# A change to a kernel

A Trainium2 kernel in Tile for eight cores. Each change is traced through the code before it is run; then its result is given, and at the end why.

## The inputs

From the reference program:

~~~python
kernel_name = 'mk_flamingo_gated_d1_seqx_r8_b95adf'
~~~

The reference program's inputs, by name, type and shape, before any split over the cores:

~~~text
x: bfloat16 [8, 128, 256]
ctx_2048: bfloat16 [8, 128, 256]
g_xattn: bfloat16 [1]
g_ffn: bfloat16 [1]
L0_xattn_ssm_kernel: bfloat16 [16, 256]
L0_xattn_D: bfloat16 [16]
L0_ffn_w_gate_up: bfloat16 [2048, 256]
L0_ffn_w_proj: bfloat16 [256, 1024]
~~~

## The kernel

This version passes the check below.

~~~python
import concourse.bass as bass
import concourse.tile as tile
from concourse import mybir
AX = ("core_a", "core_b", "hbm")
F32 = mybir.dt.float32
BF = mybir.dt.bfloat16
U16 = mybir.dt.uint16
ALU = mybir.AluOpType
ACTF = mybir.ActivationFunctionType
ENG = mybir.EngineType
GROUPS = [list(range(8))]
def input_shard_spec():
    return {
        "x": (None, AX, None),
        "ctx_2048": (None, AX, None),
        "L0_xattn_ssm_kernel": (AX, None),
        "L0_xattn_D": (AX,),
        "L0_ffn_w_gate_up": (AX, None),
        "L0_ffn_w_proj": (None, AX),
    }
def sub_ap(t, ap):
    return bass.AP(t.tensor, t.offset, [list(t.ap[0])] + [list(a) for a in ap])
def kernel(tc, ins, outs):
    nc = tc.nc
    V, A, PE, G, SP = nc.vector, nc.scalar, nc.tensor, nc.gpsimd, nc.sync
    x, ctx = ins["x"], ins["ctx_2048"]
    ker, dvec = ins["L0_xattn_ssm_kernel"], ins["L0_xattn_D"]
    wgu, wp = ins["L0_ffn_w_gate_up"], ins["L0_ffn_w_proj"]
    out = outs[0]
    with (
        tc.sbuf_pool(name="sb", bufs=1) as sb,
        tc.psum_pool(name="ps", bufs=1) as ps,
        tc.tile_pool(name="dr", bufs=1, space=bass.MemoryType.DRAM) as dr,
        tc.manual_schedule(engines={ENG.DVE, ENG.Activation, ENG.PE, ENG.Pool, ENG.SP}),
    ):
        C = sb.tile([128, 256], BF, name="C")
        X = sb.tile([128, 256], BF, name="X")
        WA = sb.tile([128, 8, 64], BF, name="WA")
        WB = sb.tile([128, 4, 64], BF, name="WB")
        Tl = sb.tile([128, 2, 128], BF, name="Tl")
        Td = sb.tile([128, 2, 128], BF, name="Td")
        gt = sb.tile([128, 2], BF, name="gt")
        dt_ = sb.tile([128, 2], BF, name="dt_")
        zero = sb.tile([2, 128], BF, name="zero")
        ones = sb.tile([128, 256], BF, name="ones")
        half = sb.tile([128, 1], F32, name="half")
        tpad = dr.tile([2, 384], BF, name="tpad")
        E = sb.tile([128, 256], BF, name="E")
        I = sb.tile([128, 128], BF, name="I")
        J = sb.tile([128, 128], BF, name="J")
        Zd = sb.tile([128, 128], BF, name="Zd")
        Zo = sb.tile([128, 128], BF, name="Zo")
        V.memset(zero[:], 0.0)
        V.memset(ones[:], 1.0)
        A.dma_start(out=tpad[:, 128:384], in_=ker[:, :])
        A.preload_act_table_set("silu_and_others")
        SP.dma_start(out=C[:], in_=ctx[:, :, :].rearrange("b c l -> (b c) l"))
        SP.dma_start(
            out=WA[:].rearrange("p (t g) e -> p t (g e)", t=2), in_=wgu[:, :].rearrange("(t p) d -> p t d", t=2)
        )
        A.dma_start(out=X[:], in_=x[:, :, :].rearrange("b c l -> (b c) l"))
        G.dma_start(out=tpad[:, 0:128], in_=zero[:])
        k_ = ker[:, :]
        SP.dma_start(out=Tl[:], in_=bass.AP(k_.tensor, k_.offset + 1, [[1, 128], [256, 2], [1, 128]]))
        A.dma_start(
            out=WB[:].rearrange("p (t g) e -> p t (g e)", t=2), in_=wp[:, :].rearrange("(t p) d -> p t d", t=2)
        )
        tp = tpad[:, :]
        SP.dma_start(out=Td[:], in_=bass.AP(tp.tensor, tp.offset + 1, [[1, 128], [384, 2], [1, 128]]))
        SP.dma_start(out=gt[:, 0:1], in_=ins["g_xattn"][:].unsqueeze(0).partition_broadcast(128))
        SP.dma_start(out=dt_[:], in_=dvec[:].unsqueeze(0).partition_broadcast(128))
        SP.dma_start(out=gt[:, 1:2], in_=ins["g_ffn"][:].unsqueeze(0).partition_broadcast(128))
        V.memset(half[:], -0.5)
        V.memset(Zo[:], -1.0 / 256)
        G.affine_select(
            out=E[:], in_=ones[:], pattern=[[-8, 2], [-16, 8], [0, 2], [-1, 8]],
            compare_op=ALU.is_equal, fill=0.0, base=0, channel_multiplier=1,
        )
        G.affine_select(
            out=I[:], in_=ones[:, 0:128], pattern=[[-1, 128]],
            compare_op=ALU.is_equal, fill=0.0, base=0, channel_multiplier=1,
        )
        G.affine_select(
            out=J[:], in_=ones[:, 0:128], pattern=[[1, 128]],
            compare_op=ALU.is_equal, fill=0.0, base=-127, channel_multiplier=1,
        )
        V.tensor_scalar(Zd[:], I[:], -1.0 / 256, None, ALU.add)
        mineA = sb.tile([128, 512], BF, name="mineA")
        mineB = sb.tile([128, 256], BF, name="mineB")
        everyA = sb.tile([128, 8, 512], BF, name="everyA")
        everyB = sb.tile([128, 8, 256], BF, name="everyB")
        fin = sb.tile([128, 256], BF, name="fin")
        allo = sb.tile([128, 8, 256], BF, name="allo")
        col = tc.collective(replica_groups=GROUPS, shared_outs=[everyA[:], everyB[:], allo[:]], sems=3)
        cc = col.__enter__()
        kps = ps.tile([128, 2, 256], F32, name="kps", tag="k")
        kx = sb.tile([128, 2, 256], BF, name="kx")
        kv = [sb.tile([128, 16, 64], BF, name=f"kv{t}") for t in range(2)]
        Cr = sb.tile([128, 2, 128], BF, name="Cr")
        V.tensor_copy(Cr[:], sub_ap(C[:, 127:], [[128, 2], [-1, 128]]))
        for t in range(2):
            PE.matmul(kps[:, t, :], Cr[:, t, :], E[:], start=True, stop=True)
        A.copy(kx[:, 0, :], kps[:, 0, :])
        A.copy(kx[:, 1, :], kps[:, 1, :])
        def quant_scales(W, n, nm):
            asum = sb.tile([128, n], F32, name="asum" + nm)
            sc = sb.tile([128, n], BF, name="sc" + nm)
            thr = sb.tile([128, n], F32, name="thr" + nm)
            aw = sb.tile([128, n, 64], BF, name="aw" + nm)
            V.tensor_reduce(asum[:], W[:], mybir.AxisListType.X, ALU.add, apply_absolute_value=True)
            V.tensor_scalar(sc[:], asum[:], 1.0 / 64, 1e-8, ALU.mult, ALU.max)
            V.tensor_scalar(thr[:], sc[:], 0.501953125, None, ALU.mult)
            V.tensor_scalar(aw[:].bitcast(U16), W[:].bitcast(U16), 0x7FFF, None, ALU.bitwise_and)
            return sc, thr, aw
        def quant_sign(W, n, nm, sc):
            sg = sb.tile([128, n, 64], BF, name="sg" + nm)
            A.activation(sg[:], W[:], ACTF.Sign)
            G.tensor_tensor(sg[:], sg[:], sub_ap(sc[:], [[1, n], [0, 64]]), ALU.mult)
            return sg
        def quant_fin(n, nm, thr, aw, sg):
            mk = sb.tile([128, n, 64], BF, name="mk" + nm)
            wq = sb.tile([128, n, 64], BF, name="wq" + nm)
            V.tensor_tensor(mk[:], aw[:], sub_ap(thr[:].bitcast(BF)[:, 1:], [[2, n], [0, 64]]), ALU.is_gt)
            V.tensor_tensor(wq[:], mk[:], sg[:], ALU.mult)
            return wq
        scA, thrA, awA = quant_scales(WA, 8, "A")
        sgA = quant_sign(WA, 8, "A", scA)
        def make_kv(t):
            src = kx[:, t, :]
            V.tensor_tensor(
                sub_ap(kv[t][:, :, :], [[64, 16], [8, 8], [1, 8]]),
                sub_ap(src, [[16, 16], [1, 8], [1, 8]]),
                sub_ap(src, [[16, 16], [0, 8], [1, 8]]),
                ALU.mult,
            )
        st = sb.tile([128, 6], F32, name="st")
        mv = sb.tile([128, 2], F32, name="mv")
        rs = sb.tile([128, 1], F32, name="rs")
        nm = sb.tile([128, 1], F32, name="nm")
        Q = sb.tile([128, 256], BF, name="Q")
        Xc = sb.tile([128, 256], BF, name="Xc")
        V.bn_stats(st[:], X[:])
        V.bn_aggr(mv[:], st[:])
        V.tensor_scalar(rs[:], mv[:, 1:2], 1e-5, None, ALU.add)
        G.tensor_tensor(rs[:], rs[:], half[:], ALU.pow)
        make_kv(0)
        V.scalar_tensor_tensor(nm[:], mv[:, 0:1], -1.0, rs[:], ALU.mult, ALU.mult)
        A.activation(Q[:], X[:], ACTF.Identity, bias=nm[:], scale=rs[:])
        qps = ps.tile([128, 2, 256], F32, name="qps", tag="k")
        qx = sb.tile([128, 2, 256], BF, name="qx")
        wqA = quant_fin(8, "A", thrA, awA, sgA)
        wtA = ps.tile([128, 512], BF, name="wtA", tag="w")
        wqf = wqA[:].rearrange("p g e -> p (g e)")
        for t in range(2):
            for k in range(2):
                PE.transpose(
                    wtA[:, k * 256 + t * 128:k * 256 + t * 128 + 128],
                    wqf[:, t * 256 + k * 128:t * 256 + k * 128 + 128], I[:],
                )
        A.copy(mineA[:], wtA[:])
        incA = cc.remote_dma_broadcast_einops(everyA[:], mineA[:], remote_sem=cc.sems[0], repeat="R p f -> S p R f")
        for t in range(2):
            PE.matmul(qps[:, t, :], Q[:, t * 128:(t + 1) * 128], E[:], start=True, stop=True)
        th = sb.tile([128, 2], F32, name="th")
        A.activation(th[:], gt[:], ACTF.Tanh)
        make_kv(1)
        df = sb.tile([128, 2], F32, name="df")
        dj = sb.tile([128, 2, 128], BF, name="dj")
        V.tensor_copy(df[:], dt_[:])
        for h in range(2):
            V.tensor_scalar(dj[:, h, :], J[:], df[:, h:h + 1], None, ALU.mult)
        V.tensor_tensor(Td[:], Td[:], dj[:], ALU.add)
        P = [sb.tile([128, 8, 8, 2, 8], BF, name=f"P{lt}") for lt in range(2)]
        y = [[ps.tile([128, 512], F32, name=f"y{lt}{h}", tag=f"b{lt * 2 + h}") for h in range(2)] for lt in range(2)]
        ys = [sb.tile([128, 512], BF, name=f"ys{lt}") for lt in range(2)]
        def kvh(t, h):
            return kv[t][:, h * 8:(h + 1) * 8, :].rearrange("p b e -> p (b e)")
        for h in range(2):
            PE.matmul(y[1][h][:], Tl[:, h, :], kvh(0, h), start=True, stop=False)
        for h in range(2):
            PE.matmul(y[0][h][:], Td[:, h, :], kvh(0, h), start=True, stop=True)
        for h in range(2):
            PE.matmul(y[1][h][:], Td[:, h, :], kvh(1, h), start=False, stop=True)
        A.activation(qx[:, 0, :], qps[:, 0, :], ACTF.Identity, scale=th[:, 0:1])
        A.activation(qx[:, 1, :], qps[:, 1, :], ACTF.Identity, scale=th[:, 0:1])
        A.activation(Xc[:], X[:], ACTF.Identity, bias=mv[:, 0:1], scale=-1.0)
        xc = [ps.tile([128, 128], F32, name=f"xc{t}", tag=f"xc{t}") for t in range(2)]
        nI = sb.tile([128, 128], BF, name="nI")
        G.tensor_scalar(nI[:], I[:], -1.0, None, ALU.mult)
        for t in range(2):
            PE.matmul(xc[t][:], Xc[:, t * 128:(t + 1) * 128], nI[:], start=True, stop=False)
        for lt in range(2):
            A.copy(ys[lt][:], y[lt][1][:])
            for h in range(2):
                yy = y[lt][0] if h == 0 else ys[lt]
                V.tensor_tensor(
                    P[lt][:, :, :, h, :].rearrange("p s b j -> p b s j"),
                    sub_ap(yy[:], [[64, 8], [8, 8], [1, 8]]),
                    sub_ap(qx[:, lt, h * 128:], [[16, 8], [1, 8], [1, 8]]),
                    ALU.mult,
                )
                for s in range(8):
                    for t in range(2):
                        PE.matmul(
                            sub_ap(xc[t][:, h * 8:], [[16, 8], [1, 8]]),
                            (Zd if t == lt else Zo)[:], P[lt][:, s, :, h, :],
                            start=False, stop=(lt == 1 and h == 1 and s == 7),
                        )
        scB, thrB, awB = quant_scales(WB, 4, "B")
        sgB = quant_sign(WB, 4, "B", scB)
        wqB = quant_fin(4, "B", thrB, awB, sgB)
        wtB = ps.tile([128, 256], BF, name="wtB", tag="w")
        wqf = wqB[:].rearrange("p g e -> p (g e)")
        yT = [sb.tile([128, 128], BF, name=f"yT{t}") for t in range(2)]
        sq = [sb.tile([128, 128], BF, name=f"sq{t}") for t in range(2)]
        V.tensor_copy(yT[0][:], xc[0][:])
        A.copy(yT[1][:], xc[1][:])
        for t in range(2):
            A.activation(sq[t][:], xc[t][:], ACTF.Square, scale=1.0 / 16)
        for t in range(2):
            PE.transpose(wtB[:, t * 128:t * 128 + 128], wqf[:, t * 128:t * 128 + 128], I[:])
        V.tensor_copy(mineB[:], wtB[:])
        incB = cc.remote_dma_broadcast_einops(everyB[:], mineB[:], remote_sem=cc.sems[1], repeat="R p f -> S p R f")
        cc.wait_inc(cc.sems[0], incA, acquire=[everyA[:]])
        cc.wait_inc(cc.sems[1], incB, acquire=[everyB[:]])
        g_, u_ = [], []
        var = ps.tile([128, 1], F32, name="var", tag="w")
        rs2 = sb.tile([128, 1], F32, name="rs2")
        for hf in range(2):
            for up in range(2):
                b_ = ps.tile([128, 512], F32, name=f"gu{hf}{up}", tag=f"b{hf * 2 + up}")
                (u_ if up else g_).append(b_)
                for k in range(2):
                    r = up * 4 + hf * 2
                    PE.matmul(
                        b_[:], yT[k][:], everyA[:, r:r + 2, k * 256:(k + 1) * 256],
                        start=(k == 0), stop=(k == 1),
                    )
                if hf == 0 and up == 0:
                    for t in range(2):
                        PE.matmul(var[:], sq[t][:], ones[:, 0:1], start=(t == 0), stop=(t == 1))
                    V.tensor_scalar(rs2[:], var[:], 1e-5, None, ALU.add)
                    G.tensor_tensor(rs2[:], rs2[:], half[:], ALU.pow)
        xn = ps.tile([128, 256], F32, name="xn", tag="k")
        xs = sb.tile([128, 256], F32, name="xs")
        sil = [sb.tile([128, 512], BF, name=f"sil{i}") for i in range(2)]
        hh = [sb.tile([128, 512], BF, name=f"hh{i}") for i in range(2)]
        hs = sb.tile([128, 512], BF, name="hs")
        ss = sb.tile([128, 2], F32, name="ss")
        hT = [sb.tile([128, 512], BF, name=f"hT{i}") for i in range(2)]
        hTp = [ps.tile([128, 512], BF, name=f"hTp{i}", tag=f"xc{i}") for i in range(2)]
        o = ps.tile([128, 256], F32, name="o", tag="w")
        rr = sb.tile([128, 1], F32, name="rr")
        def natural(lt):
            ncol = slice(lt * 128, (lt + 1) * 128)
            PE.matmul(xn[:, ncol], I[:], X[:, ncol], start=True, stop=False)
            for s in range(8):
                PE.matmul(
                    xn[:, ncol], P[lt][:, s, :, :, :].rearrange("p b h j -> p (b h j)"), I[:],
                    start=False, stop=(s == 7),
                )
        def flip(i):
            for q in range(4):
                PE.transpose(hTp[i][:, q * 128:(q + 1) * 128], hh[i][:, q * 128:(q + 1) * 128], I[:])
        def proj(i):
            for q in range(4):
                PE.matmul(
                    o[:], hT[i][:, q * 128:(q + 1) * 128], everyB[:, i * 4 + q, :],
                    start=(i == 0 and q == 0), stop=(i == 1 and q == 3),
                )
        for i in range(2):
            A.activation(sil[i][:], g_[i][:], ACTF.Silu, scale=rs2[:])
        natural(0)
        natural(1)
        V.scalar_tensor_tensor(hh[0][:], u_[0][:], rs2[:], sil[0][:], ALU.mult, ALU.mult)
        flip(0)
        A.activation(hs[:], hh[0][:], ACTF.Square, accum_out=ss[:, 0:1])
        V.scalar_tensor_tensor(hh[1][:], u_[1][:], rs2[:], sil[1][:], ALU.mult, ALU.mult)
        V.tensor_copy(hT[0][:], hTp[0][:])
        A.copy(xs[:], xn[:])
        flip(1)
        proj(0)
        A.activation(hs[:], hh[1][:], ACTF.Square, accum_out=ss[:, 1:2])
        V.tensor_copy(hT[1][:], hTp[1][:])
        proj(1)
        V.tensor_tensor(rr[:], ss[:, 0:1], ss[:, 1:2], ALU.add)
        V.tensor_scalar(rr[:], rr[:], 1.0 / 1024, 1.1920929e-07, ALU.mult, ALU.add)
        G.tensor_tensor(rr[:], rr[:], half[:], ALU.pow)
        G.tensor_tensor(rr[:], rr[:], th[:, 1:2], ALU.mult)
        V.scalar_tensor_tensor(fin[:], o[:], rr[:], xs[:], ALU.mult, ALU.add)
        inc = cc.remote_dma_broadcast_einops(allo[:], fin[:], remote_sem=cc.sems[2], repeat="R p f -> S p R f")
        cc.wait_inc(cc.sems[2], inc, acquire=[allo[:]])
        col.__exit__(None, None, None)
        for b in range(8):
            eng = SP if b % 2 == 0 else A
            eng.dma_start(
                out=out[b, :, :].rearrange("(r q) l -> q r l", q=16), in_=allo[b * 16:(b + 1) * 16, :, :]
            )
~~~

## The check

Each version is built for the chip and then run in the instruction-level simulator with its race detector on. The run must end, and the outputs must be finite and agree with the reference within bounds. A version can fail by a data race, a semaphore race, a deadlock, NaN or inf, wrong values, a read of memory that it has not written, or a refusal by the build. The simulator fills memory that was never written with NaN and refuses most reads of bytes that still belong to an earlier tile. Tile gives a tile its slot at its first write; tiles of one tag take their slots in the order in which the code first writes them, while other ready work may be reordered; a deadlock over slots is found when the kernel is built.

## Change 1, to the kernel above

~~~diff
--- before.py
+++ after.py
@@ -39,7 +39,8 @@
         WB = sb.tile([128, 4, 64], BF, name="WB")
         Tl = sb.tile([128, 2, 128], BF, name="Tl")
         Td = sb.tile([128, 2, 128], BF, name="Td")
-        gt = sb.tile([128, 2], BF, name="gt")
+        gx = sb.tile([128, 1], BF, name="gx")
+        gf = sb.tile([128, 1], BF, name="gf")
         dt_ = sb.tile([128, 2], BF, name="dt_")
         zero = sb.tile([2, 128], BF, name="zero")
         ones = sb.tile([128, 256], BF, name="ones")
@@ -47,29 +48,30 @@
         tpad = dr.tile([2, 384], BF, name="tpad")
         E = sb.tile([128, 256], BF, name="E")
         I = sb.tile([128, 128], BF, name="I")
-        J = sb.tile([128, 128], BF, name="J")
+        nI = sb.tile([128, 128], BF, name="nI")
+        dj = sb.tile([128, 2, 128], BF, name="dj")
         Zd = sb.tile([128, 128], BF, name="Zd")
         Zo = sb.tile([128, 128], BF, name="Zo")
+        V.memset(ones[:], 1.0)
         V.memset(zero[:], 0.0)
-        V.memset(ones[:], 1.0)
-        A.dma_start(out=tpad[:, 128:384], in_=ker[:, :])
+        SP.dma_start(out=C[:], in_=ctx[:, :, :].rearrange("b c l -> (b c) l"))
+        A.dma_start(
+            out=WA[:].rearrange("p (t g) e -> p t (g e)", t=2), in_=wgu[:, :].rearrange("(t p) d -> p t d", t=2)
+        )
         A.preload_act_table_set("silu_and_others")
-        SP.dma_start(out=C[:], in_=ctx[:, :, :].rearrange("b c l -> (b c) l"))
-        SP.dma_start(
-            out=WA[:].rearrange("p (t g) e -> p t (g e)", t=2), in_=wgu[:, :].rearrange("(t p) d -> p t d", t=2)
-        )
-        A.dma_start(out=X[:], in_=x[:, :, :].rearrange("b c l -> (b c) l"))
+        SP.dma_start(out=X[:], in_=x[:, :, :].rearrange("b c l -> (b c) l"))
+        G.dma_start(out=tpad[:, 128:384], in_=ker[:, :])
         G.dma_start(out=tpad[:, 0:128], in_=zero[:])
         k_ = ker[:, :]
         SP.dma_start(out=Tl[:], in_=bass.AP(k_.tensor, k_.offset + 1, [[1, 128], [256, 2], [1, 128]]))
-        A.dma_start(
-            out=WB[:].rearrange("p (t g) e -> p t (g e)", t=2), in_=wp[:, :].rearrange("(t p) d -> p t d", t=2)
-        )
+        SP.dma_start(out=dt_[:], in_=dvec[:].unsqueeze(0).partition_broadcast(128))
         tp = tpad[:, :]
         SP.dma_start(out=Td[:], in_=bass.AP(tp.tensor, tp.offset + 1, [[1, 128], [384, 2], [1, 128]]))
-        SP.dma_start(out=gt[:, 0:1], in_=ins["g_xattn"][:].unsqueeze(0).partition_broadcast(128))
-        SP.dma_start(out=dt_[:], in_=dvec[:].unsqueeze(0).partition_broadcast(128))
-        SP.dma_start(out=gt[:, 1:2], in_=ins["g_ffn"][:].unsqueeze(0).partition_broadcast(128))
+        SP.dma_start(out=gx[:], in_=ins["g_xattn"][:].unsqueeze(0).partition_broadcast(128))
+        SP.dma_start(
+            out=WB[:].rearrange("p (t g) e -> p t (g e)", t=2), in_=wp[:, :].rearrange("(t p) d -> p t d", t=2)
+        )
+        SP.dma_start(out=gf[:], in_=ins["g_ffn"][:].unsqueeze(0).partition_broadcast(128))
         V.memset(half[:], -0.5)
         V.memset(Zo[:], -1.0 / 256)
         G.affine_select(
@@ -80,11 +82,8 @@
             out=I[:], in_=ones[:, 0:128], pattern=[[-1, 128]],
             compare_op=ALU.is_equal, fill=0.0, base=0, channel_multiplier=1,
         )
-        G.affine_select(
-            out=J[:], in_=ones[:, 0:128], pattern=[[1, 128]],
-            compare_op=ALU.is_equal, fill=0.0, base=-127, channel_multiplier=1,
-        )
         V.tensor_scalar(Zd[:], I[:], -1.0 / 256, None, ALU.add)
+        V.tensor_scalar(nI[:], I[:], -1.0, None, ALU.mult)
         mineA = sb.tile([128, 512], BF, name="mineA")
         mineB = sb.tile([128, 256], BF, name="mineB")
         everyA = sb.tile([128, 8, 512], BF, name="everyA")
@@ -93,104 +92,123 @@
         allo = sb.tile([128, 8, 256], BF, name="allo")
         col = tc.collective(replica_groups=GROUPS, shared_outs=[everyA[:], everyB[:], allo[:]], sems=3)
         cc = col.__enter__()
-        kps = ps.tile([128, 2, 256], F32, name="kps", tag="k")
-        kx = sb.tile([128, 2, 256], BF, name="kx")
+        G.affine_select(
+            out=dj[:], in_=sub_ap(dt_[:], [[1, 2], [0, 128]]), pattern=[[0, 2], [1, 128]],
+            compare_op=ALU.is_equal, fill=0.0, base=-127, channel_multiplier=1,
+        )
+        warm = ps.tile([128, 256], F32, name="warm", tag="b3")
+        def spin(n):
+            for _ in range(n):
+                PE.matmul(warm[:], ones[:, 0:128], ones[:], start=True, stop=True)
+        kps = [ps.tile([128, 256], F32, name=f"kps{t}", tag=["k", "w"][t]) for t in range(2)]
+        kx = [sb.tile([128, 256], BF, name=f"kx{t}") for t in range(2)]
         kv = [sb.tile([128, 16, 64], BF, name=f"kv{t}") for t in range(2)]
         Cr = sb.tile([128, 2, 128], BF, name="Cr")
         V.tensor_copy(Cr[:], sub_ap(C[:, 127:], [[128, 2], [-1, 128]]))
-        for t in range(2):
-            PE.matmul(kps[:, t, :], Cr[:, t, :], E[:], start=True, stop=True)
-        A.copy(kx[:, 0, :], kps[:, 0, :])
-        A.copy(kx[:, 1, :], kps[:, 1, :])
-        def quant_scales(W, n, nm):
-            asum = sb.tile([128, n], F32, name="asum" + nm)
-            sc = sb.tile([128, n], BF, name="sc" + nm)
-            thr = sb.tile([128, n], F32, name="thr" + nm)
-            aw = sb.tile([128, n, 64], BF, name="aw" + nm)
-            V.tensor_reduce(asum[:], W[:], mybir.AxisListType.X, ALU.add, apply_absolute_value=True)
-            V.tensor_scalar(sc[:], asum[:], 1.0 / 64, 1e-8, ALU.mult, ALU.max)
-            V.tensor_scalar(thr[:], sc[:], 0.501953125, None, ALU.mult)
-            V.tensor_scalar(aw[:].bitcast(U16), W[:].bitcast(U16), 0x7FFF, None, ALU.bitwise_and)
-            return sc, thr, aw
-        def quant_sign(W, n, nm, sc):
-            sg = sb.tile([128, n, 64], BF, name="sg" + nm)
-            A.activation(sg[:], W[:], ACTF.Sign)
-            G.tensor_tensor(sg[:], sg[:], sub_ap(sc[:], [[1, n], [0, 64]]), ALU.mult)
-            return sg
-        def quant_fin(n, nm, thr, aw, sg):
-            mk = sb.tile([128, n, 64], BF, name="mk" + nm)
-            wq = sb.tile([128, n, 64], BF, name="wq" + nm)
-            V.tensor_tensor(mk[:], aw[:], sub_ap(thr[:].bitcast(BF)[:, 1:], [[2, n], [0, 64]]), ALU.is_gt)
-            V.tensor_tensor(wq[:], mk[:], sg[:], ALU.mult)
-            return wq
-        scA, thrA, awA = quant_scales(WA, 8, "A")
-        sgA = quant_sign(WA, 8, "A", scA)
-        def make_kv(t):
-            src = kx[:, t, :]
-            V.tensor_tensor(
+        spin(9)
+        for t in range(2):
+            PE.matmul(kps[t][:], Cr[:, t, :], E[:], start=True, stop=True)
+        spin(7)
+        for t in range(2):
+            A.copy(kx[t][:], kps[t][:])
+        def make_kv(t, eng):
+            eng.tensor_tensor(
                 sub_ap(kv[t][:, :, :], [[64, 16], [8, 8], [1, 8]]),
-                sub_ap(src, [[16, 16], [1, 8], [1, 8]]),
-                sub_ap(src, [[16, 16], [0, 8], [1, 8]]),
+                sub_ap(kx[t][:], [[16, 16], [1, 8], [1, 8]]),
+                sub_ap(kx[t][:], [[16, 16], [0, 8], [1, 8]]),
                 ALU.mult,
             )
+        class Quant:
+            def __init__(self, W, n, tag):
+                self.W, self.n = W, n
+                self.asum = sb.tile([128, n], F32, name="asum" + tag)
+                self.sc = sb.tile([128, n, 2], BF, name="sc" + tag)
+                self.hs = sb.tile([128, n, 2], BF, name="hs" + tag)
+                self.aw = sb.tile([128, n, 64], BF, name="aw" + tag)
+                self.sg = sb.tile([128, n, 64], BF, name="sg" + tag)
+                self.mk = sb.tile([128, n, 64], BF, name="mk" + tag)
+                self.wq = sb.tile([128, n, 64], BF, name="wq" + tag)
+            def v4(self, t):
+                return t[:].rearrange("p n (a b) -> p n a b", b=2)
+            def pair(self, t):
+                return sub_ap(t[:], [[2, self.n], [0, 32], [1, 2]])
+            def reduce(self):
+                V.tensor_reduce(self.asum[:], self.W[:], mybir.AxisListType.X, ALU.add, apply_absolute_value=True)
+            def sign(self):
+                A.activation(self.sg[:], self.W[:], ACTF.Sign)
+            def scale(self):
+                V.tensor_scalar(
+                    self.sc[:], sub_ap(self.asum[:], [[1, self.n], [0, 2]]), 1.0 / 64, 1e-8, ALU.mult, ALU.max
+                )
+            def halfscale(self):
+                V.tensor_scalar(self.hs[:], self.sc[:], 0.5, None, ALU.mult)
+            def absolute(self):
+                V.tensor_scalar(self.aw[:].bitcast(U16), self.W[:].bitcast(U16), 0x7FFF, None, ALU.bitwise_and)
+            def finish(self):
+                V.tensor_tensor(self.v4(self.mk), self.v4(self.aw), self.pair(self.hs), ALU.is_gt)
+                V.tensor_tensor(self.v4(self.sg), self.v4(self.sg), self.pair(self.sc), ALU.mult)
+                V.tensor_tensor(self.wq[:], self.mk[:], self.sg[:], ALU.mult)
+                return self.wq[:].rearrange("p g e -> p (g e)")
+        qa, qb = Quant(WA, 8, "A"), Quant(WB, 4, "B")
         st = sb.tile([128, 6], F32, name="st")
         mv = sb.tile([128, 2], F32, name="mv")
+        ve = sb.tile([128, 1], F32, name="ve")
         rs = sb.tile([128, 1], F32, name="rs")
         nm = sb.tile([128, 1], F32, name="nm")
         Q = sb.tile([128, 256], BF, name="Q")
         Xc = sb.tile([128, 256], BF, name="Xc")
+        th = sb.tile([128, 2], F32, name="th")
+        qa.reduce()
+        qa.sign()
         V.bn_stats(st[:], X[:])
+        qa.scale()
         V.bn_aggr(mv[:], st[:])
-        V.tensor_scalar(rs[:], mv[:, 1:2], 1e-5, None, ALU.add)
-        G.tensor_tensor(rs[:], rs[:], half[:], ALU.pow)
-        make_kv(0)
+        qa.halfscale()
+        V.tensor_scalar(ve[:], mv[:, 1:2], 1e-5, None, ALU.add)
+        G.tensor_tensor(rs[:], ve[:], half[:], ALU.pow)
+        make_kv(1, G)
+        make_kv(0, V)
+        V.tensor_tensor(Td[:], Td[:], dj[:], ALU.add)
         V.scalar_tensor_tensor(nm[:], mv[:, 0:1], -1.0, rs[:], ALU.mult, ALU.mult)
+        A.activation(Xc[:], X[:], ACTF.Identity, bias=mv[:, 0:1], scale=-1.0)
+        A.activation(th[:, 0:1], gx[:], ACTF.Tanh)
         A.activation(Q[:], X[:], ACTF.Identity, bias=nm[:], scale=rs[:])
-        qps = ps.tile([128, 2, 256], F32, name="qps", tag="k")
-        qx = sb.tile([128, 2, 256], BF, name="qx")
-        wqA = quant_fin(8, "A", thrA, awA, sgA)
-        wtA = ps.tile([128, 512], BF, name="wtA", tag="w")
-        wqf = wqA[:].rearrange("p g e -> p (g e)")
-        for t in range(2):
-            for k in range(2):
-                PE.transpose(
-                    wtA[:, k * 256 + t * 128:k * 256 + t * 128 + 128],
-                    wqf[:, t * 256 + k * 128:t * 256 + k * 128 + 128], I[:],
-                )
-        A.copy(mineA[:], wtA[:])
-        incA = cc.remote_dma_broadcast_einops(everyA[:], mineA[:], remote_sem=cc.sems[0], repeat="R p f -> S p R f")
-        for t in range(2):
-            PE.matmul(qps[:, t, :], Q[:, t * 128:(t + 1) * 128], E[:], start=True, stop=True)
-        th = sb.tile([128, 2], F32, name="th")
-        A.activation(th[:], gt[:], ACTF.Tanh)
-        make_kv(1)
-        df = sb.tile([128, 2], F32, name="df")
-        dj = sb.tile([128, 2, 128], BF, name="dj")
-        V.tensor_copy(df[:], dt_[:])
-        for h in range(2):
-            V.tensor_scalar(dj[:, h, :], J[:], df[:, h:h + 1], None, ALU.mult)
-        V.tensor_tensor(Td[:], Td[:], dj[:], ALU.add)
+        qa.absolute()
+        wqf = qa.finish()
         P = [sb.tile([128, 8, 8, 2, 8], BF, name=f"P{lt}") for lt in range(2)]
         y = [[ps.tile([128, 512], F32, name=f"y{lt}{h}", tag=f"b{lt * 2 + h}") for h in range(2)] for lt in range(2)]
         ys = [sb.tile([128, 512], BF, name=f"ys{lt}") for lt in range(2)]
         def kvh(t, h):
             return kv[t][:, h * 8:(h + 1) * 8, :].rearrange("p b e -> p (b e)")
+        qps = ps.tile([128, 2, 256], F32, name="qps", tag="k")
+        qx = sb.tile([128, 2, 256], BF, name="qx")
+        wtA = ps.tile([128, 512], BF, name="wtA", tag="w")
+        xc = [ps.tile([128, 128], F32, name=f"xc{t}", tag=f"xc{t}") for t in range(2)]
+        for h in range(2):
+            PE.matmul(y[0][h][:], Td[:, h, :], kvh(0, h), start=True, stop=True)
+        A.copy(ys[0][:], y[0][1][:])
+        for t in range(2):
+            PE.matmul(qps[:, t, :], Q[:, t * 128:(t + 1) * 128], E[:], start=True, stop=True)
+        for t in range(2):
+            A.activation(qx[:, t, :], qps[:, t, :], ACTF.Identity, scale=th[:, 0:1])
         for h in range(2):
             PE.matmul(y[1][h][:], Tl[:, h, :], kvh(0, h), start=True, stop=False)
-        for h in range(2):
-            PE.matmul(y[0][h][:], Td[:, h, :], kvh(0, h), start=True, stop=True)
+        for t in range(2):
+            for k in range(2):
+                PE.transpose(
+                    wtA[:, k * 256 + t * 128:k * 256 + t * 128 + 128],
+                    wqf[:, t * 256 + k * 128:t * 256 + k * 128 + 128], I[:],
+                )
+        A.copy(mineA[:], wtA[:])
+        incA = cc.remote_dma_broadcast_einops(everyA[:], mineA[:], remote_sem=cc.sems[0], repeat="R p f -> S p R f")
+        for t in range(2):
+            PE.matmul(xc[t][:], Xc[:, t * 128:(t + 1) * 128], nI[:], start=True, stop=False)
         for h in range(2):
             PE.matmul(y[1][h][:], Td[:, h, :], kvh(1, h), start=False, stop=True)
-        A.activation(qx[:, 0, :], qps[:, 0, :], ACTF.Identity, scale=th[:, 0:1])
-        A.activation(qx[:, 1, :], qps[:, 1, :], ACTF.Identity, scale=th[:, 0:1])
-        A.activation(Xc[:], X[:], ACTF.Identity, bias=mv[:, 0:1], scale=-1.0)
-        xc = [ps.tile([128, 128], F32, name=f"xc{t}", tag=f"xc{t}") for t in range(2)]
-        nI = sb.tile([128, 128], BF, name="nI")
-        G.tensor_scalar(nI[:], I[:], -1.0, None, ALU.mult)
-        for t in range(2):
-            PE.matmul(xc[t][:], Xc[:, t * 128:(t + 1) * 128], nI[:], start=True, stop=False)
+        A.copy(ys[1][:], y[1][1][:])
+        qb.sign()
+        A.activation(th[:, 1:2], gf[:], ACTF.Tanh)
         for lt in range(2):
-            A.copy(ys[lt][:], y[lt][1][:])
             for h in range(2):
                 yy = y[lt][0] if h == 0 else ys[lt]
                 V.tensor_tensor(
@@ -206,47 +224,50 @@
                             (Zd if t == lt else Zo)[:], P[lt][:, s, :, h, :],
                             start=False, stop=(lt == 1 and h == 1 and s == 7),
                         )
-        scB, thrB, awB = quant_scales(WB, 4, "B")
-        sgB = quant_sign(WB, 4, "B", scB)
-        wqB = quant_fin(4, "B", thrB, awB, sgB)
+            if lt == 0:
+                qb.reduce()
+        qb.scale()
+        qb.absolute()
+        qb.halfscale()
+        wqf = qb.finish()
         wtB = ps.tile([128, 256], BF, name="wtB", tag="w")
-        wqf = wqB[:].rearrange("p g e -> p (g e)")
         yT = [sb.tile([128, 128], BF, name=f"yT{t}") for t in range(2)]
         sq = [sb.tile([128, 128], BF, name=f"sq{t}") for t in range(2)]
-        V.tensor_copy(yT[0][:], xc[0][:])
-        A.copy(yT[1][:], xc[1][:])
+        for t in range(2):
+            A.copy(yT[t][:], xc[t][:])
         for t in range(2):
             A.activation(sq[t][:], xc[t][:], ACTF.Square, scale=1.0 / 16)
+        cc.wait_inc(cc.sems[0], incA, acquire=[everyA[:]])
+        var = ps.tile([128, 1], F32, name="var", tag="k")
+        rs2 = sb.tile([128, 1], F32, name="rs2")
+        gu = [[ps.tile([128, 512], F32, name=f"gu{hf}{up}", tag=f"b{hf * 2 + up}") for up in range(2)] for hf in range(2)]
+        def gate_up(hf, up):
+            r = up * 4 + hf * 2
+            for k in range(2):
+                PE.matmul(
+                    gu[hf][up][:], yT[k][:], everyA[:, r:r + 2, k * 256:(k + 1) * 256],
+                    start=(k == 0), stop=(k == 1),
+                )
         for t in range(2):
             PE.transpose(wtB[:, t * 128:t * 128 + 128], wqf[:, t * 128:t * 128 + 128], I[:])
-        V.tensor_copy(mineB[:], wtB[:])
+        V.tensor_scalar(mineB[:], wtB[:], th[:, 1:2], None, ALU.mult)
+        gate_up(0, 0)
+        for t in range(2):
+            PE.matmul(var[:], sq[t][:], ones[:, 0:1], start=(t == 0), stop=(t == 1))
+        V.tensor_scalar(rs2[:], var[:], 1e-5, None, ALU.add)
+        G.tensor_tensor(rs2[:], rs2[:], half[:], ALU.pow)
         incB = cc.remote_dma_broadcast_einops(everyB[:], mineB[:], remote_sem=cc.sems[1], repeat="R p f -> S p R f")
-        cc.wait_inc(cc.sems[0], incA, acquire=[everyA[:]])
         cc.wait_inc(cc.sems[1], incB, acquire=[everyB[:]])
-        g_, u_ = [], []
-        var = ps.tile([128, 1], F32, name="var", tag="w")
-        rs2 = sb.tile([128, 1], F32, name="rs2")
-        for hf in range(2):
-            for up in range(2):
-                b_ = ps.tile([128, 512], F32, name=f"gu{hf}{up}", tag=f"b{hf * 2 + up}")
-                (u_ if up else g_).append(b_)
-                for k in range(2):
-                    r = up * 4 + hf * 2
-                    PE.matmul(
-                        b_[:], yT[k][:], everyA[:, r:r + 2, k * 256:(k + 1) * 256],
-                        start=(k == 0), stop=(k == 1),
-                    )
-                if hf == 0 and up == 0:
-                    for t in range(2):
-                        PE.matmul(var[:], sq[t][:], ones[:, 0:1], start=(t == 0), stop=(t == 1))
-                    V.tensor_scalar(rs2[:], var[:], 1e-5, None, ALU.add)
-                    G.tensor_tensor(rs2[:], rs2[:], half[:], ALU.pow)
+        gate_up(0, 1)
+        gate_up(1, 0)
+        gate_up(1, 1)
         xn = ps.tile([128, 256], F32, name="xn", tag="k")
         xs = sb.tile([128, 256], F32, name="xs")
-        sil = [sb.tile([128, 512], BF, name=f"sil{i}") for i in range(2)]
-        hh = [sb.tile([128, 512], BF, name=f"hh{i}") for i in range(2)]
-        hs = sb.tile([128, 512], BF, name="hs")
-        ss = sb.tile([128, 2], F32, name="ss")
+        sil = [sb.tile([128, 256], BF, name=f"sil{i}") for i in range(4)]
+        hh = [sb.tile([128, 256], BF, name=f"hh{i}") for i in range(4)]
+        hs = sb.tile([128, 256], BF, name="hs")
+        ss = sb.tile([128, 4], F32, name="ss")
+        sm = sb.tile([128, 2], F32, name="sm")
         hT = [sb.tile([128, 512], BF, name=f"hT{i}") for i in range(2)]
         hTp = [ps.tile([128, 512], BF, name=f"hTp{i}", tag=f"xc{i}") for i in range(2)]
         o = ps.tile([128, 256], F32, name="o", tag="w")
@@ -260,39 +281,50 @@
                     start=False, stop=(s == 7),
                 )
         def flip(i):
-            for q in range(4):
-                PE.transpose(hTp[i][:, q * 128:(q + 1) * 128], hh[i][:, q * 128:(q + 1) * 128], I[:])
+            for q in range(2):
+                PE.transpose(
+                    hTp[i // 2][:, (i % 2) * 256 + q * 128:(i % 2) * 256 + (q + 1) * 128],
+                    hh[i][:, q * 128:(q + 1) * 128], I[:],
+                )
         def proj(i):
             for q in range(4):
                 PE.matmul(
                     o[:], hT[i][:, q * 128:(q + 1) * 128], everyB[:, i * 4 + q, :],
                     start=(i == 0 and q == 0), stop=(i == 1 and q == 3),
                 )
-        for i in range(2):
-            A.activation(sil[i][:], g_[i][:], ACTF.Silu, scale=rs2[:])
+        def silu(i):
+            sl = slice((i % 2) * 256, (i % 2) * 256 + 256)
+            A.activation(sil[i][:], gu[i // 2][0][:, sl], ACTF.Silu, scale=rs2[:])
+        def glu(i):
+            sl = slice((i % 2) * 256, (i % 2) * 256 + 256)
+            V.scalar_tensor_tensor(hh[i][:], gu[i // 2][1][:, sl], rs2[:], sil[i][:], ALU.mult, ALU.mult)
+        def square(i):
+            A.activation(hs[:], hh[i][:], ACTF.Square, scale=1.0 / 32, accum_out=ss[:, i:i + 1])
         natural(0)
         natural(1)
-        V.scalar_tensor_tensor(hh[0][:], u_[0][:], rs2[:], sil[0][:], ALU.mult, ALU.mult)
+        for i in range(4):
+            silu(i)
+        for i in range(4):
+            glu(i)
+            if i == 2:
+                V.tensor_copy(hT[0][:], hTp[0][:])
+        A.copy(xs[:], xn[:])
+        for i in range(4):
+            square(i)
         flip(0)
-        A.activation(hs[:], hh[0][:], ACTF.Square, accum_out=ss[:, 0:1])
-        V.scalar_tensor_tensor(hh[1][:], u_[1][:], rs2[:], sil[1][:], ALU.mult, ALU.mult)
-        V.tensor_copy(hT[0][:], hTp[0][:])
-        A.copy(xs[:], xn[:])
         flip(1)
+        flip(2)
         proj(0)
-        A.activation(hs[:], hh[1][:], ACTF.Square, accum_out=ss[:, 1:2])
+        flip(3)
         V.tensor_copy(hT[1][:], hTp[1][:])
         proj(1)
-        V.tensor_tensor(rr[:], ss[:, 0:1], ss[:, 1:2], ALU.add)
-        V.tensor_scalar(rr[:], rr[:], 1.0 / 1024, 1.1920929e-07, ALU.mult, ALU.add)
-        G.tensor_tensor(rr[:], rr[:], half[:], ALU.pow)
-        G.tensor_tensor(rr[:], rr[:], th[:, 1:2], ALU.mult)
+        V.tensor_scalar(sm[:, 0:1], ss[:, 0:1], ss[:, 1:2], ss[:, 2:3], ALU.add, ALU.add)
+        V.tensor_scalar(sm[:, 1:2], sm[:, 0:1], ss[:, 3:4], 1.1920929e-07, ALU.add, ALU.add)
+        G.tensor_tensor(rr[:], sm[:, 1:2], half[:], ALU.pow)
         V.scalar_tensor_tensor(fin[:], o[:], rr[:], xs[:], ALU.mult, ALU.add)
-        inc = cc.remote_dma_broadcast_einops(allo[:], fin[:], remote_sem=cc.sems[2], repeat="R p f -> S p R f")
+        inc = cc.remote_dma_broadcast_einops(allo[:], fin[:], remote_sem=cc.sems[2], repeat="R (b q) l -> S (R q) b l", sizes={"q": 16})
         cc.wait_inc(cc.sems[2], inc, acquire=[allo[:]])
         col.__exit__(None, None, None)
-        for b in range(8):
-            eng = SP if b % 2 == 0 else A
-            eng.dma_start(
-                out=out[b, :, :].rearrange("(r q) l -> q r l", q=16), in_=allo[b * 16:(b + 1) * 16, :, :]
-            )
+        for half_, eng in ((0, SP), (1, A)):
+            bs = slice(half_ * 4, half_ * 4 + 4)
+            eng.dma_start(out=out[bs, :, :].rearrange("b p l -> p b l"), in_=allo[:, bs, :])
~~~

### Trace

1. The diff, hunk by hunk.
 - Setup: `gt` becomes `gx` and `gf`. `J` goes, and `nI` and `dj` are declared early. Input DMAs change queue and order.
 - Masks: the `J` select goes, and `V.tensor_scalar(Zd...)` is joined by `V.tensor_scalar(nI...)`.
 - After `col.__enter__`: `dj` comes from `affine_select` over `dt_`; `warm` (tag b3) and `spin` are new; `kps` splits over tags k and w; `kx` splits in two; `make_kv` takes an engine; class `Quant` replaces three functions.
 - Middle: LayerNorm, kv, y, qps, wtA, xc are reordered; `th` is written in two columns.
 - B side: `qb.*`, `wtB` (tag w), `mineB` scaled by `th[:, 1:2]`, `var` moved to tag k, `gu` and `gate_up`, and the wait on `sems[0]` placed before `incB`.
 - Tail: `sil`/`hh` become four quarters, `ss` [128,4], `sm`; `hTp` (tags xc0, xc1) and `hT` stay; `silu/glu/square/flip` are reordered.
 - Output: the broadcast gets a rearranged pattern and two output DMAs replace eight.

2. Setup names. `gx` is written by an SP DMA and read by `A.activation(th[:, 0:1], gx[:], ACTF.Tanh)`; `gf` is read by the second Tanh. `tpad` columns 0:128 come from `zero`, columns 128:384 from `ker`, both traced before `Td` reads it. For the select, `base=-127`, `pattern=[[0, 2], [1, 128]]`, `channel_multiplier=1` give p + j - 127: p=0 keeps j=127, p=64 keeps j=63, p=127 keeps j=0. Input `[[1, 2], [0, 128]]` gives `dt_[p, h]`. That equals the old J times D, in BF both ways. `dt_` is DMA-written before the select in the trace. Closed.

3. PSUM tags, bufs=1. k: `kps0`, `qps`, `var`, `xn`. w: `kps1`, `wtA`, `wtB`, `o`. b3: `warm`, `y11`, `gu11`. b0 to b2: `y` then `gu`. xc0/xc1: `xc` then `hTp`. That is eight tags at one 2 KiB bank each, so eight banks.
 Can an earlier tile block? `kps[1]` is read by `A.copy(kx[1])` before `wtA` in the code; `warm` has only PE writes, all before `y11`. `var` is read by `V.tensor_scalar(rs2...)`, traced before `natural(0)` writes `xn`. `mineB` reads `wtB` before `proj(0)` writes `o`. No cycle among these.

4. `Quant` arithmetic. `sc` is [128,n,2] from `asum` viewed `[[1, n], [0, 2]]`; shapes match. `pair` is [128,n,32,2] and `v4` is [128,n,32,2]. Is 0.5 the same threshold as 0.501953125? The old F32 product was read by its upper half, a truncation: m(1 + 1/256) with m in [1,2) adds less than 1/128, one BF step, so truncation returns m, that is sc/2. Same threshold. For qa, `sign` precedes `finish`; `scale`, `halfscale`, `absolute` too. For qb: `sign`, `reduce` after lt=0, `scale`, `absolute`, `halfscale`, `finish`. All written before read.

5. Middle order. `make_kv(1, G)` uses SBUF operands only, so the Trainium skill's PSUM page, which bars GpSimd from PSUM, does not bar it. `kv[1]` is read by `PE.matmul(y[1][h][:], Td[:, h, :], kvh(1, h), start=False...)` later. `Td` gains `dj` before `y[0]`. `y[1][h]` opens with `start=True` on `Tl` and closes with `stop=True`; the transposes and `xc` between use other banks. `xc[t]` opens with `nI`, then 2x2x8 accumulating matmuls per t follow as before. `ys[0]` and `ys[1]` are copied after their groups stop. `mv`, `rs`, `nm` precede `Q` and `Xc`. Closed.

6. Collectives. Three semaphores, one per broadcast, each with its own wait. Does the wait on `sems[0]` before `incB` block a peer? It needs only `incA` from all cores, and each sends `incA` earlier without depending on B. No circle. `"R (b q) l -> S (R q) b l"` with q=16: fin row b*16+q of rank R lands at partition R*16+q, slot b; the output `out[bs]` as "b p l -> p b l" then has channel p = R*16+q. Consistent.

7. Tail scaling. `square` uses scale 1/32, so the sum carries 1/1024. `sm[:, 0:1]` adds ss0, ss1, ss2; `sm[:, 1:2]` adds ss3 and the epsilon. `th[:, 1:2]` moved from `rr` into `mineB`. The same product apart from rounding. The two pointer scalars are both F32 and so share one dtype, as the Trainium skill's VectorE page demands.

8. Tail order, by hand. Code order is: `natural(0)`, `natural(1)`, `silu(0..3)`, then the loop
 `for i in range(4): glu(i); if i == 2: V.tensor_copy(hT[0][:], hTp[0][:])`.
 i=0 writes `hh[0]`, i=1 writes `hh[1]`, i=2 writes `hh[2]` and then reads `hTp[0]`. i=3 writes `hh[3]`. After that come `A.copy(xs...)`, four `square`, and only then `flip(0)`, `flip(1)`, `flip(2)`, `proj(0)`, `flip(3)`.
 Who writes `hTp[0]` before that copy? The only writers are `flip(0)` (columns 0:256) and `flip(1)` (columns 256:512), via `hTp[i // 2]`. Both stand after the loop. The previous version had `flip(0)` before `V.tensor_copy(hT[0][:], hTp[0][:])`.

9. Could dependencies still put the flips first? Dependencies are collected per instruction from the access history as traced. At the copy the history of `hTp[0]` is empty, so no read-after-write edge exists; `flip(0)` gets a write-after-read edge against the copy instead. The copy is thus tied to run before its data. `manual_schedule` lists DVE, and nothing printed moves the copy across its own later edge. By contrast `hT[1]` is copied after `flip(2)` and `flip(3)`, which is right.

10. What the copy sees. `hTp[0]` shares tag xc0 with `xc[0]`, and gets its slot only at its first write, which is `flip(0)`. When the copy is met it has no written bytes: the bank holds `xc[0]` data. That is a read of bytes never written under this tile or still belonging to another tile. An alternative form is that the slot request of the copy cannot be met before `flip(0)`, which waits on the copy, a slot deadlock at build. The reading of an unwritten tile is the plain form; the printed lines do not decide how the builder words it.

11. Weighing. Steps 2 to 7 close. Step 9 stands on every schedule: `hT[0]` is copied from an unwritten `hTp[0]`, feeding `proj(0)` and all outputs. The forecast is a failure as a read of unwritten or foreign tile memory, with deadlock over the slot as the second possibility and wrong values as a distant third.

Verdict before the run: it reads memory that it has not written, or goes out of bounds (chance of passing: 4 in 100).

### Result

The version read memory that it had not written, or went out of bounds.

~~~text
concourse.bass_interp.WorkerFailure: Worker process crashed during simulation: 1 (exit code 1), 2 (exit code 1), 3 (exit code 1), 4 (exit code 1), 5 (exit code 1), 6 (exit code 1), 7 (exit code 1), 8 (exit code 1)
Worker 1 raised RuntimeError: Attempt to read data for psum tensor hTp0_381 (id: 19) accessed memory that's potentially conflicting with
- xc0_234 (line 186, id: 10)
(The other workers' errors are in this exception's `raised`, and on stderr.)
~~~

## Trying a fix

Step 8 found this fault: the refused hTp0_381 (id 19) is `hTp[0]` as `V.tensor_copy(hT[0][:], hTp[0][:])` reads it, and xc0_234 (id 10) is `xc[0]` of the same tag. The repair must trace `flip(0)` and `flip(1)` before that copy.

~~~diff
--- before.py
+++ after.py
@@ -308,10 +308,10 @@
             glu(i)
             if i == 2:
+                flip(0)
+                flip(1)
                 V.tensor_copy(hT[0][:], hTp[0][:])
         A.copy(xs[:], xn[:])
         for i in range(4):
             square(i)
-        flip(0)
-        flip(1)
         flip(2)
         proj(0)
~~~

All 512 columns of `hTp[0]` are now written before the copy, from `hh[0]` and `hh[1]`, which the loop has already written. The order within PE and within DVE stays that of the change, and `xc[0]` has had its last reader, so no slot cycle arises. The remaining risk lies in what the crash hid: the rearranged broadcast into `allo`, the two output DMAs and the final numbers, which traced consistently. Chance of passing: 88 in 100.

The patched version passed the check.

The run confirms that with `flip(0)` and `flip(1)` traced before the copy no further fault shows, the rearranged broadcast and the two output DMAs included; the patched version was not run on a chip. The patch cures the fault and keeps the change's order within PE and within DVE, so it gives up no part of it. Each flip could as well stand right after its own `glu(i)`.

## Why change 1 failed

The deciding rule is the check's own on slots: a tile gets its slot at its first write, and most reads of bytes that still belong to an earlier tile are refused, this `V.tensor_copy` among them. Program order therefore has to put the writes of the bytes that a read takes before that read. Before the change `flip(0)` filled the whole of `hTp[0]` ahead of its copy; the change split that work over two calls and left both after the read.

By the code a chip would be harmed as well: `hT[0]` would take old bank contents instead of the transposed `hh[0]` and `hh[1]`, and `proj(0)` would carry them into `o` and the output. Not run on a chip.

The trace in hindsight. Step 8 decided it, and step 10 named the shared tag. The result settles step 10's open doubt: the build let the unwritten read through and the simulator refused it, so no slot deadlock was reported. In step 6, `cc.wait_inc` by default executes nothing and holds no engine, and later accesses to `everyA` wait; its conclusion of no circle stands. Steps 3 and 4 hold on recount: eight tags, threshold sc/2. The patched version passed with the broadcasts and tail scaling of steps 6 and 7 unchanged.

To carry over. When a tail is reordered into loops over quarters, list for each read of a tile the writes of the bytes it takes, and check that they stand before it in program order, above all where the tile reuses the tag of an earlier tile. A later write to the tile, or one to bytes that this read does not take, may stand after it.
